# Moving the negation and bf16 high/low split of the attention row maxima from the Vector engine to GpSimd

A Trainium2 kernel in raw Bass, reviewed for correctness before it was run.

## The reference

~~~python
import numpy as np
import jax
import jax.numpy as jnp
def _softmax(x, axis=-1):
    return jax.nn.softmax(x, axis=axis)
def _gelu(x):
    return jax.nn.gelu(x, approximate=True)
def _silu(x):
    return jax.nn.silu(x)
def _sigmoid(x):
    return jax.nn.sigmoid(x)
def _layernorm(x, axis=-1, eps=1e-05):
    m = jnp.mean(x, axis=axis, keepdims=True)
    v = jnp.var(x, axis=axis, keepdims=True)
    return (x - m) / jnp.sqrt(v + eps)
def _scatter_add(tgt, idx, src, axis=0):
    return tgt.at[idx].add(src)
def _segment_sum(src, seg, n):
    return jax.ops.segment_sum(src, seg, n)
kernel_name = 'mk_hybrid_d1_jaxref_r4_9d0803'
def setup_inputs(seed: int=0):
    np.random.seed(seed)
    _w = jnp.asarray
    def _L0_attn_a_setup():
        import jax, jax.numpy as jnp
        import numpy as np
        HIDDEN = 256
        NUM_HEADS = 16
        NUM_KV = 4
        HEAD_DIM = HIDDEN // NUM_HEADS
        GROUPS = NUM_HEADS // NUM_KV
        SCALE = HEAD_DIM ** 0.5
        key = jax.random.key(seed)
        ks = jax.random.split(key, 9)
        s = 0.02
        B, N = (4, 512)
        return {'x': jax.random.normal(ks[0], (B, N, HIDDEN), dtype=jnp.float32), 'Wq': jax.random.normal(ks[1], (HIDDEN, NUM_HEADS * HEAD_DIM), dtype=jnp.float32) * s, 'bq': jnp.zeros((NUM_HEADS * HEAD_DIM,), dtype=jnp.float32), 'Wk': jax.random.normal(ks[2], (HIDDEN, NUM_KV * HEAD_DIM), dtype=jnp.float32) * s, 'bk': jnp.zeros((NUM_KV * HEAD_DIM,), dtype=jnp.float32), 'Wv': jax.random.normal(ks[3], (HIDDEN, NUM_KV * HEAD_DIM), dtype=jnp.float32) * s, 'bv': jnp.zeros((NUM_KV * HEAD_DIM,), dtype=jnp.float32), 'Wo': jax.random.normal(ks[4], (NUM_HEADS * HEAD_DIM, HIDDEN), dtype=jnp.float32) * s, 'bo': jnp.zeros((HIDDEN,), dtype=jnp.float32)}
    _L0_attn_a_in = _L0_attn_a_setup()
    def _L0_attn_b_setup():
        import jax, jax.numpy as jnp
        import numpy as np
        B, N, EMBED, HEADS = (1, 512, 256, 16)
        HD = EMBED // HEADS
        BASE = 10000.0
        EPS = 1e-05
        def _rope(t):
            d = t.shape[-1]
            n = t.shape[-2]
            inv_freq = 1.0 / BASE ** (jnp.arange(0, d, 2, dtype=jnp.float32) / d)
            pos = jnp.arange(n, dtype=jnp.float32)
            ang = pos[:, None] * inv_freq[None, :]
            cos = jnp.concatenate([jnp.cos(ang), jnp.cos(ang)], axis=-1)
            sin = jnp.concatenate([jnp.sin(ang), jnp.sin(ang)], axis=-1)
            t1, t2 = (t[..., :d // 2], t[..., d // 2:])
            rot = jnp.concatenate([-t2, t1], axis=-1)
            return t * cos + rot * sin
        key = jax.random.key(seed)
        ks = jax.random.split(key, 7)
        s = EMBED ** (-0.5)
        return {'x': jax.random.normal(ks[0], (B, N, EMBED), dtype=jnp.float32), 'Wq': jax.random.normal(ks[1], (EMBED, EMBED), dtype=jnp.float32) * s, 'Wk': jax.random.normal(ks[2], (EMBED, EMBED), dtype=jnp.float32) * s, 'Wv': jax.random.normal(ks[3], (EMBED, EMBED), dtype=jnp.float32) * s, 'Wo': jax.random.normal(ks[4], (EMBED, EMBED), dtype=jnp.float32) * s, 'Wg1': jax.random.normal(ks[5], (EMBED, HD), dtype=jnp.float32) * s, 'Wg2': jax.random.normal(ks[6], (HD, EMBED), dtype=jnp.float32) * HD ** (-0.5), 'ln_w': jnp.ones((EMBED,), dtype=jnp.float32), 'ln_b': jnp.zeros((EMBED,), dtype=jnp.float32)}
    _L0_attn_b_in = _L0_attn_b_setup()
    def _L0_ffn_setup():
        import jax, jax.numpy as jnp
        import numpy as np
        B, S, DIM = (4, 1024, 256)
        BASE_COUPLING = 0.1
        NUM_CYCLES = 3
        def _gelu(x):
            return jax.nn.gelu(x, approximate=False)
        def _coupling_net(h, w1, b1, w2, b2, w3, b3, w4, b4):
            h = _gelu(h @ w1 + b1)
            h = _gelu(h @ w2 + b2)
            h = _gelu(h @ w3 + b3)
            return jax.nn.sigmoid(h @ w4 + b4)
        def _global_net(h, w1, b1, w2, b2, w3, b3):
            h = _gelu(h @ w1 + b1)
            h = _gelu(h @ w2 + b2)
            return jax.nn.sigmoid(h @ w3 + b3)
        def _twist(x):
            o_r, o_i, p_r, p_i = jnp.split(x, 4, axis=-1)
            return jnp.concatenate([p_r, -p_i, -o_r, o_i], axis=-1)
        key = jax.random.key(seed)
        ks = jax.random.split(key, 9)
        d = DIM
        def w(k, fan_in, fan_out):
            return jax.random.normal(k, (fan_in, fan_out), dtype=jnp.float32) / np.sqrt(fan_in).astype(np.float32)
        inp = {'x': jax.random.normal(ks[0], (B, S, d), dtype=jnp.float32)}
        cn_dims = [(d, d), (d, d // 2), (d // 2, d // 4), (d // 4, 1)]
        for i, (a, b) in enumerate(cn_dims):
            inp[f'cn_w{i + 1}'] = w(ks[1 + i], a, b)
            inp[f'cn_b{i + 1}'] = jnp.zeros((b,), dtype=jnp.float32)
        gc_dims = [(d, d // 2), (d // 2, d // 4), (d // 4, 1)]
        for i, (a, b) in enumerate(gc_dims):
            inp[f'gc_w{i + 1}'] = w(ks[5 + i], a, b)
            inp[f'gc_b{i + 1}'] = jnp.zeros((b,), dtype=jnp.float32)
        inp['adaptive_range'] = jnp.full((1,), 0.2, dtype=jnp.float32)
        return inp
    _L0_ffn_in = _L0_ffn_setup()
    _d = {'L0_attn_a_x': _L0_attn_a_in['x'], 'L0_attn_a_Wq': _L0_attn_a_in['Wq'], 'L0_attn_a_bq': _L0_attn_a_in['bq'], 'L0_attn_a_Wk': _L0_attn_a_in['Wk'], 'L0_attn_a_bk': _L0_attn_a_in['bk'], 'L0_attn_a_Wv': _L0_attn_a_in['Wv'], 'L0_attn_a_bv': _L0_attn_a_in['bv'], 'L0_attn_a_Wo': _L0_attn_a_in['Wo'], 'L0_attn_a_bo': _L0_attn_a_in['bo'], 'L0_attn_b_Wq': _L0_attn_b_in['Wq'], 'L0_attn_b_Wk': _L0_attn_b_in['Wk'], 'L0_attn_b_Wv': _L0_attn_b_in['Wv'], 'L0_attn_b_Wo': _L0_attn_b_in['Wo'], 'L0_attn_b_Wg1': _L0_attn_b_in['Wg1'], 'L0_attn_b_Wg2': _L0_attn_b_in['Wg2'], 'L0_attn_b_ln_w': _L0_attn_b_in['ln_w'], 'L0_attn_b_ln_b': _L0_attn_b_in['ln_b'], 'L0_ffn_cn_w1': _L0_ffn_in['cn_w1'], 'L0_ffn_cn_b1': _L0_ffn_in['cn_b1'], 'L0_ffn_cn_w2': _L0_ffn_in['cn_w2'], 'L0_ffn_cn_b2': _L0_ffn_in['cn_b2'], 'L0_ffn_cn_w3': _L0_ffn_in['cn_w3'], 'L0_ffn_cn_b3': _L0_ffn_in['cn_b3'], 'L0_ffn_cn_w4': _L0_ffn_in['cn_w4'], 'L0_ffn_cn_b4': _L0_ffn_in['cn_b4'], 'L0_ffn_gc_w1': _L0_ffn_in['gc_w1'], 'L0_ffn_gc_b1': _L0_ffn_in['gc_b1'], 'L0_ffn_gc_w2': _L0_ffn_in['gc_w2'], 'L0_ffn_gc_b2': _L0_ffn_in['gc_b2'], 'L0_ffn_gc_w3': _L0_ffn_in['gc_w3'], 'L0_ffn_gc_b3': _L0_ffn_in['gc_b3'], 'L0_ffn_adaptive_range': _L0_ffn_in['adaptive_range']}
    _x0 = _d['L0_attn_a_x']
    _d['L0_attn_a_x'] = jax.random.normal(jax.random.fold_in(jax.random.key(seed), 1), (2, 2048, 256), dtype=_x0.dtype)
    del _x0
    return _d
def reference(L0_attn_a_x, L0_attn_a_Wq, L0_attn_a_bq, L0_attn_a_Wk, L0_attn_a_bk, L0_attn_a_Wv, L0_attn_a_bv, L0_attn_a_Wo, L0_attn_a_bo, L0_attn_b_Wq, L0_attn_b_Wk, L0_attn_b_Wv, L0_attn_b_Wo, L0_attn_b_Wg1, L0_attn_b_Wg2, L0_attn_b_ln_w, L0_attn_b_ln_b, L0_ffn_cn_w1, L0_ffn_cn_b1, L0_ffn_cn_w2, L0_ffn_cn_b2, L0_ffn_cn_w3, L0_ffn_cn_b3, L0_ffn_cn_w4, L0_ffn_cn_b4, L0_ffn_gc_w1, L0_ffn_gc_b1, L0_ffn_gc_w2, L0_ffn_gc_b2, L0_ffn_gc_w3, L0_ffn_gc_b3, L0_ffn_adaptive_range):
    def _L0_attn_a_ref(x, Wq, bq, Wk, bk, Wv, bv, Wo, bo):
        import jax, jax.numpy as jnp
        import numpy as np
        HIDDEN = 256
        NUM_HEADS = 16
        NUM_KV = 4
        HEAD_DIM = HIDDEN // NUM_HEADS
        GROUPS = NUM_HEADS // NUM_KV
        SCALE = HEAD_DIM ** 0.5
        B, N, _ = x.shape
        q = x @ Wq + bq
        k = x @ Wk + bk
        v = x @ Wv + bv
        q = q.reshape(B, N, NUM_HEADS, HEAD_DIM).transpose(0, 2, 1, 3)
        q = q.reshape(B, NUM_KV, GROUPS, N, HEAD_DIM).transpose(0, 2, 1, 3, 4)
        k = k.reshape(B, N, NUM_KV, HEAD_DIM).transpose(0, 2, 1, 3)
        v = v.reshape(B, N, NUM_KV, HEAD_DIM).transpose(0, 2, 1, 3)
        scores = jnp.einsum('bghnd,bhsd->bghns', q, k)
        attn = jax.nn.softmax(scores / SCALE, axis=-1)
        out = jnp.einsum('bghns,bhsd->bghnd', attn, v)
        out = out.transpose(0, 3, 1, 2, 4).reshape(B, N, NUM_HEADS * HEAD_DIM)
        return out @ Wo + bo
    def _L0_attn_b_ref(x, Wq, Wk, Wv, Wo, Wg1, Wg2, ln_w, ln_b):
        import jax, jax.numpy as jnp
        import numpy as np
        B, N, EMBED, HEADS = (1, 512, 256, 16)
        HD = EMBED // HEADS
        BASE = 10000.0
        EPS = 1e-05
        def _rope(t):
            d = t.shape[-1]
            n = t.shape[-2]
            inv_freq = 1.0 / BASE ** (jnp.arange(0, d, 2, dtype=jnp.float32) / d)
            pos = jnp.arange(n, dtype=jnp.float32)
            ang = pos[:, None] * inv_freq[None, :]
            cos = jnp.concatenate([jnp.cos(ang), jnp.cos(ang)], axis=-1)
            sin = jnp.concatenate([jnp.sin(ang), jnp.sin(ang)], axis=-1)
            t1, t2 = (t[..., :d // 2], t[..., d // 2:])
            rot = jnp.concatenate([-t2, t1], axis=-1)
            return t * cos + rot * sin
        b, n, _ = x.shape
        q = jax.nn.silu(x @ Wq)
        k = jax.nn.silu(x @ Wk)
        v = x @ Wv
        split = lambda t: t.reshape(b, n, HEADS, HD).transpose(0, 2, 1, 3)
        q, k, v = (split(q), split(k), split(v))
        q = _rope(q)
        k = _rope(k)
        energy = jnp.einsum('bhnd,bhmd->bhnm', q, k)
        mask = jnp.tril(jnp.ones((n, n), dtype=energy.dtype))
        energy = energy * mask
        out = jnp.einsum('bhnm,bhmd->bhnd', energy, v)
        out = out.transpose(0, 2, 1, 3).reshape(b, n, EMBED)
        gate = jax.nn.sigmoid(x @ Wg1 @ Wg2)
        out = out * gate
        mu = out.mean(axis=-1, keepdims=True)
        var = ((out - mu) ** 2).mean(axis=-1, keepdims=True)
        out = (out - mu) / jnp.sqrt(var + EPS) * ln_w + ln_b
        return out @ Wo
    def _L0_ffn_ref(x, cn_w1, cn_b1, cn_w2, cn_b2, cn_w3, cn_b3, cn_w4, cn_b4, gc_w1, gc_b1, gc_w2, gc_b2, gc_w3, gc_b3, adaptive_range):
        import jax, jax.numpy as jnp
        import numpy as np
        B, S, DIM = (4, 1024, 256)
        BASE_COUPLING = 0.1
        NUM_CYCLES = 3
        def _gelu(x):
            return jax.nn.gelu(x, approximate=False)
        def _coupling_net(h, w1, b1, w2, b2, w3, b3, w4, b4):
            h = _gelu(h @ w1 + b1)
            h = _gelu(h @ w2 + b2)
            h = _gelu(h @ w3 + b3)
            return jax.nn.sigmoid(h @ w4 + b4)
        def _global_net(h, w1, b1, w2, b2, w3, b3):
            h = _gelu(h @ w1 + b1)
            h = _gelu(h @ w2 + b2)
            return jax.nn.sigmoid(h @ w3 + b3)
        def _twist(x):
            o_r, o_i, p_r, p_i = jnp.split(x, 4, axis=-1)
            return jnp.concatenate([p_r, -p_i, -o_r, o_i], axis=-1)
        global_context = x.mean(axis=1, keepdims=True)
        gf = _global_net(global_context, gc_w1, gc_b1, gc_w2, gc_b2, gc_w3, gc_b3)
        out = x
        for _ in range(NUM_CYCLES):
            tf = _coupling_net(out, cn_w1, cn_b1, cn_w2, cn_b2, cn_w3, cn_b3, cn_w4, cn_b4)
            combined = 0.7 * gf + 0.3 * tf
            coupling = BASE_COUPLING + adaptive_range * (combined - 0.5) * 2.0
            out = out + coupling * _twist(out)
        return out
    x = L0_attn_a_x
    x = x + _L0_attn_a_ref(_layernorm(x, axis=-1), L0_attn_a_Wq, L0_attn_a_bq, L0_attn_a_Wk, L0_attn_a_bk, L0_attn_a_Wv, L0_attn_a_bv, L0_attn_a_Wo, L0_attn_a_bo)
    x = x + _L0_ffn_ref(_layernorm(x, axis=-1), L0_ffn_cn_w1, L0_ffn_cn_b1, L0_ffn_cn_w2, L0_ffn_cn_b2, L0_ffn_cn_w3, L0_ffn_cn_b3, L0_ffn_cn_w4, L0_ffn_cn_b4, L0_ffn_gc_w1, L0_ffn_gc_b1, L0_ffn_gc_w2, L0_ffn_gc_b2, L0_ffn_gc_w3, L0_ffn_gc_b3, L0_ffn_adaptive_range)
    x = x + _L0_attn_b_ref(_layernorm(x, axis=-1), L0_attn_b_Wq, L0_attn_b_Wk, L0_attn_b_Wv, L0_attn_b_Wo, L0_attn_b_Wg1, L0_attn_b_Wg2, L0_attn_b_ln_w, L0_attn_b_ln_b)
    x = x + _L0_ffn_ref(_layernorm(x, axis=-1), L0_ffn_cn_w1, L0_ffn_cn_b1, L0_ffn_cn_w2, L0_ffn_cn_b2, L0_ffn_cn_w3, L0_ffn_cn_b3, L0_ffn_cn_w4, L0_ffn_cn_b4, L0_ffn_gc_w1, L0_ffn_gc_b1, L0_ffn_gc_w2, L0_ffn_gc_b2, L0_ffn_gc_w3, L0_ffn_gc_b3, L0_ffn_adaptive_range)
    return x
_drawn_inputs = setup_inputs
def setup_inputs(seed=0):
    import zlib
    import numpy as np
    out = dict(_drawn_inputs(seed))
    spreads = {'L0_attn_a_bq': (0.0, 0.8),
     'L0_attn_a_bk': (0.0, 0.8),
     'L0_attn_a_bv': (0.0, 0.1),
     'L0_attn_a_bo': (0.0, 0.1),
     'L0_attn_b_ln_w': (1.0, 0.2),
     'L0_attn_b_ln_b': (0.0, 0.1),
     'L0_ffn_cn_b1': (0.0, 0.8),
     'L0_ffn_cn_b2': (0.0, 0.8),
     'L0_ffn_cn_b3': (0.0, 0.8),
     'L0_ffn_gc_b1': (0.0, 0.8),
     'L0_ffn_gc_b2': (0.0, 0.8)}
    factors = {'L0_attn_a_Wq': 8.0,
     'L0_attn_a_Wk': 8.0,
     'L0_attn_a_Wv': 8.0,
     'L0_ffn_cn_w1': 4.834,
     'L0_ffn_cn_w2': 5.05,
     'L0_ffn_cn_w3': 3.992,
     'L0_ffn_cn_w4': 4.475,
     'L0_ffn_gc_w1': 8.0,
     'L0_ffn_gc_w2': 8.0,
     'L0_ffn_gc_w3': 3.377}
    for name, (base, spread) in spreads.items():
        noise = np.random.default_rng([zlib.crc32(name.encode()), seed]).standard_normal(out[name].shape)
        drawn = base * np.exp(spread * noise) if base else spread * noise
        out[name] = jnp.asarray(drawn.astype(out[name].dtype))
    for name, factor in factors.items():
        out[name] = (out[name] * factor).astype(out[name].dtype)
    return out
~~~

## The kernel before

This version passed the check below.

Parts that the change does not touch are left out, as marked.

~~~python
from contextlib import ExitStack
import numpy as np
import concourse.bass as bass
from concourse import mybir
F32 = mybir.dt.float32
BF16 = mybir.dt.bfloat16
ACT = mybir.ActivationFunctionType
ALU = mybir.AluOpType
AX_X = mybir.AxisListType.X
P = 128
BATCH, SEQ, DIM = 2, 2048, 256
TOKENS = BATCH * SEQ
KT = DIM // P
CH = 512
NCH = TOKENS // CH
HEADS, KV_HEADS, HD = 16, 4, 16
GROUP = HEADS // KV_HEADS
KVD = KV_HEADS * HD
EPS = 1e-5
CPG = SEQ // CH
NKV = BATCH * KV_HEADS
STEPS = NKV * CPG
KTILES = SEQ // P
UNITS = KTILES * GROUP
QT = CH // P
KC = SEQ // CH
MAXU = GROUP * QT * KC
REDUCED = MAXU + 1
SWAPS = (MAXU // 2, MAXU // 2 + 2)
EARLY = (STEPS - KV_HEADS) * GROUP
HALF = P // 2
JP = GROUP // 2
COARSE = 4 * HD
FINE = 2 * HD
FINE_M = FINE + 2
STORED = 16 * KT
FREE = NCH - 2
BLOCK = MAXU // (NCH - FREE)
LOADED_MAX = 16 * 16
LOADED = 16 * (16 + 8)
CYCLES = 3
FN = CYCLES * NCH
AHEAD = 16
NEG = 2 * GROUP * QT
S_BANK, S_RING = 3, 4
GLOBAL_AT = (3, 8)
PAIRS = ((0, 0), (0, 1), (0, 2), (1, 0), (1, 1), (0, 3), (2, 0), (1, 2), (1, 3), (2, 1), (2, 2), (2, 3))
ORDER = tuple((pair[0], 2 * pair[1] + o) if pair else None for pair in PAIRS for o in range(2))
SLOTS = len(ORDER)
LAST = (CYCLES - 1) * NCH + 1
TAIL = BATCH * CPG // 2
TILES = TOKENS // P
TPB = SEQ // P
HPK = P // HD
def hybrid_block(nc, x, wq, bq, wk, bk, wv, bv, wo, bo, lq, lk, lv, lo, g1, g2, ln_w, ln_b,
                 c1, d1, c2, d2, c3, d3, c4, d4, e1, f1, e2, f2, e3, f3, ar,
                 ident_in, cos_in, sin_in, causal_in, head_in, diag_in, sign_in, out):
    with ExitStack() as ctx:
        def sb(name, shape, dt=F32):
            return ctx.enter_context(nc.sbuf_tensor(name, shape, dt))
        def sem(name):
            return ctx.enter_context(nc.semaphore(name))
        q_scr = nc.dram_tensor("q_scr", [STEPS, GROUP, 3, HD, CH], BF16, kind="Internal").ap()
        k_scr = nc.dram_tensor("k_scr", [NKV, 3, HD, SEQ], BF16, kind="Internal").ap()
        z_scr = nc.dram_tensor("z_scr", [2, CYCLES - 1, TOKENS], F32, kind="Internal").ap()
        o_scr = nc.dram_tensor("o_scr", [STEPS, GROUP, 32, CH], F32, kind="Internal").ap()
        inv_scr = nc.dram_tensor("inv_scr", [STEPS * GROUP, CH], F32, kind="Internal").ap()
        ps = ctx.enter_context(nc.psum_tensor("ps", [P, 8, CH], F32))
        X = sb("X", [P, TILES, DIM])
        YT = sb("YT", [P, KT, TOKENS])
# ... lines 71 to 106 left out
        first_weights = [
# ... lines 108 to 110 left out
            (bias[0:KVD, BK:BK + 1], col(bk)), (bias[KVD:P, BK:BK + 1], col(bk)),
            (bv_s[:], bv.rearrange("(a n) -> a n", a=1).broadcast_to((P, KVD))),
        ]
        weights = [
            (bo_s[:], bo.rearrange("(a n) -> a n", a=1).broadcast_to((P, DIM))),
            (bias[:, D2:D2 + 1], col(d2)), (bias[0:64, D3:D3 + 1], col(d3)), (bias[64:P, D3:D3 + 1], col(d3)),
            (bias[:, D4:D4 + 1], col(d4).broadcast_to((P, 1))),
            (bias[:, F1:F1 + 1], col(f1)), (bias[0:64, F2:F2 + 1], col(f2)),
            (bias[:, F3:F3 + 1], col(f3).broadcast_to((P, 1))),
            (bias[:, AR:AR + 1], col(ar).broadcast_to((P, 1))),
            (bias[:, SG:SG + 1], sign_in),
            (wo_s[:], tiled(wo)), (c1_s[:], tiled(c1)), (c2_s[:], tiled(c2)), (c3_s[:], c3),
# ... lines 123 to 126 left out
            (cos_s[:], cos_in.rearrange("(t p) e -> p t e", p=P)),
            (sin_s[:], sin_in.rearrange("(t p) e -> p t e", p=P)),
            (causal[:], causal_in), (head[:], head_in),
            (diag[:], diag_in.rearrange("p (h e) -> p h e", h=HEADS)),
        ]
        for at_, v in ((D1, d1), (LW, ln_w), (LB, ln_b)):
            for kt in range(KT):
                weights.append((bias[:, at_ + kt:at_ + kt + 1], col(v[kt * P:(kt + 1) * P])))
        xn = sb("xn", [P, 2, 4, DIM])
        bn6 = sb("bn6", [P, 2, 4, 6])
        moments = sb("moments", [P, NCH, 4, 2])
        var4 = sb("var4", [P, NCH, 4])
        norm4 = sb("norm4", [P, NCH, 2, 4])
        root4, shift4 = norm4[:, :, 0, :], norm4[:, :, 1, :]
        eps4 = sb("eps4", [P, 4])
        mhalf4 = sb("mhalf4", [P, 4])
        minus4 = sb("minus4", [P, 4])
        one4 = sb("one4", [P, 2, 4])
        z_tok = sb("z_tok", [P, 2, NCH, 4])
        z_end = sb("z_end", [P, NCH, 4])
        c_tok = sb("c_tok", [P, 2, 2, 4])
        prod4 = sb("prod4", [P, 2, 4])
        ab4 = sb("ab4", [P, 2, 2, 4])
        own4 = sb("own4", [P, NCH, 2, 4])
        own1 = sb("own1", [P, NCH, 2, 4])
        turn4 = sb("turn4", [P, NCH, 2, 4])
        c_end = sb("c_end", [P, 2, 4])
        mix4 = sb("mix4", [P, 2, 2, 2, 4])
        v4 = sb("v4", [P, NCH, 2, 4])
        u4 = sb("u4", [P, NCH, 2, 4])
        vals = sb("vals", [P, NKV, KTILES, 32])
        den = sb("den", [P, CH])
        den_last = sb("den_last", [P, (P - EARLY) * CH // P])
        o_sb = sb("o_sb", [P, 2, CH])
        mx = sb("mx", [P, 2, MAXU])
        mxq = sb("mxq", [P, GROUP * QT])
        negq = sb("negq", [P, NEG], BF16)
        negt = sb("negt", [P, NEG], BF16)
        gmc = sb("gmc", [P, KT, NCH])
        gm = sb("gm", [P, KT, BATCH])
        gh1 = sb("gh1", [P, BATCH])
        gh2 = sb("gh2", [64, BATCH])
        gth = sb("gth", [P, BATCH])
        cb = sb("cb", [P, BATCH])
        WORK = 13 * 1024
        work = sb("work", [P, WORK])
        at = [0]
        def take(*shape, dt=F32):
            n = int(np.prod(shape))
            words = n if dt == F32 else n // 2
            ap = work[:, at[0]:at[0] + words]
            at[0] += words
            assert at[0] <= WORK, at[0]
            if dt != F32:
                ap = ap.bitcast(dt)
            names = "abcd"[:len(shape)]
            return ap.rearrange(f"p ({' '.join(names)}) -> p {' '.join(names)}", **dict(zip(names, shape)))
        qkf_a = take(2, 3, CH)
        part_a = take(2, 3, 3, CH, dt=BF16)
        projections_end = at[0]
        qkf_last = sb("qkf_b", [P, 3, CH])
        qkf_b = [take(3, CH), qkf_last[:]]
        part_b = sb("part_b", [P, 2, 3, 3, CH], BF16)
        def qkf(c):
            return qkf_a[:, c % 2] if c < CPG else qkf_b[c % 2]
        def part(c, pt):
            return (part_a if c < CPG else part_b)[:, c % 2, pt]
        at[0] = 0
        kb, qb = take(2, SEQ, dt=BF16), take(2, JP, CH, dt=BF16)
        kc, qc = take(2, SEQ, dt=BF16), take(2, JP, CH, dt=BF16)
        vst = take(2, KTILES, 32)
        at[0] = max(at[0], projections_end, WORK - 2 * SEQ)
        ka, qa = take(2, SEQ, dt=BF16), take(2, JP, CH, dt=BF16)
# ... lines 200 to 233 left out
        names = """id_ld w0_ld w_ld consts cols c_dve c_tw n_bn n_mv n_ve n_rs n_sm n_sh n_sp n_xn n_t n_y n_bo
            p_mm p_act p_res p_mid p_low p_val v_ones kb_ones a_mm a_max
            nm_hi nm_low nm_t m_ld qk_mm exp_ok pv_mm o_ev v_st den_ld den_inv inv_st o_norm o_mm
            o_res w_gt w_ge w_gm w_gs f_csum f_sum f_g f_ga f_cb f_h1 f_a1 f_h2 f_a2 f_h3 f_a3 f_z f_th f_cs f_tw f_up f_out f_as f_d z_st f_pre f_pa f_co f_ze f_c3 f_cm f_mx f_u f_v
            l_par l_vz l_ys l_qk l_vg l_silu l_v l_gate l_rt l_rope l_t l_kt l_qt l_qx l_e l_em
            l_o l_s l_sx l_oe l_ot l_r l_bn l_mv l_ve l_rs l_n l_y l_ye l_w l_x
            y_st """.split()
        S = {n: sem(n) for n in names}
        (id_ld, w0_ld, w_ld, consts, cols, c_dve, c_tw, n_bn, n_mv, n_ve, n_rs, n_sm, n_sh, n_sp, n_xn, n_t, n_y, n_bo,
         p_mm, p_act, p_res, p_mid, p_low, p_val, v_ones, kb_ones, a_mm, a_max,
         nm_hi, nm_low, nm_t, m_ld, qk_mm, exp_ok, pv_mm, o_ev, v_st, den_ld, den_inv, inv_st, o_norm, o_mm,
         o_res, w_gt, w_ge, w_gm, w_gs, f_csum, f_sum, f_g, f_ga, f_cb, f_h1, f_a1, f_h2, f_a2, f_h3, f_a3, f_z, f_th, f_cs, f_tw, f_up, f_out, f_as, f_d, z_st, f_pre, f_pa, f_co, f_ze, f_c3, f_cm, f_mx, f_u, f_v,
         l_par, l_vz, l_ys, l_qk, l_vg, l_silu, l_v, l_gate, l_rt, l_rope, l_t, l_kt, l_qt, l_qx, l_e, l_em,
# ... lines 247 to 326 left out
        def _(sp):
# ... lines 328 to 353 left out
            def load_fine(p, s, done):
                for g in range(2):
                    for r, (q_part, k_part) in enumerate(((0, 2), (2, 0))):
                        row = g * HALF + r * HD
                        sp.dma_start(qc[row:row + HD, p],
                                     q_scr[s, g:GROUP:2, q_part].rearrange("j d n -> d j n")).then_inc(done[p], 16)
                        sp.dma_start(kc[row:row + HD, p], k_scr[kv_of(s), k_part]).then_inc(done[p], 16)
            def load_scores(p, s):
# ... lines 362 to 369 left out
            def store(c, pt, done):
                b, c4 = c // CPG, c % CPG
                sp.wait_ge(done, (3 if pt == 0 else 1) * (c + 1))
                sp.dma_start(k_scr[b * KV_HEADS:(b + 1) * KV_HEADS, pt, :, ch(c4)],
                             part(c, pt)[0:64, 2, :]).then_inc(k_st[pt][buffer_of(c)], 16)
# ... lines 375 to 402 left out
            def next_maxima(s, p):
                sp.wait_ge(nm_t, s + 2)
                load_negated(1 - p)
            def refill_max(s, p):
# ... lines 407 to 411 left out
            def refill(s, p):
                load_scores(p, s + 2)
            sp.wait_ge(nm_t, 1)
            load_negated(0)
            refill_max(0, 0)
# ... lines 417 to 435 left out
            def load_inverses(c):
                for kt in range(KT):
                    r = (c * KV_HEADS + 2 * kt) * GROUP
                    sp.dma_start(a_inv[:, c % 2, kt, :],
                                 inv_scr[r:r + 2 * GROUP, :].rearrange("j (a n) -> j a n", a=1)
                                 .broadcast_to((2 * GROUP, HD, CH))).then_inc(o_ld[c % 2], 16)
            for p in range(2):
                sp.wait_ge(o_st[p], 16 * (STEPS // 2 - 1))
# ... lines 444 to 467 left out
            def by_token(k, y, q):
# ... lines 469 to 476 left out
                sp.dma_start(z_tok[:, y, own, :].rearrange("p c t -> p (c t)"),
                             tokens.rearrange("(x p) -> p x", p=P), allow_slow_non_contiguous=True).then_inc(zt_ld[q], 16)
            for k in range(2):
                for pair in PAIRS:
# ... lines 481 to 487 left out
        def _(pe):
            mm = pe.matmul
            def turn_rows(st, c, kt):
                g = st * NCH + c
                if st == 0:
                    wait(pe, n_y, 2 * c + kt if c > FREE else 2 * (c - 2) + kt + 1)
                elif st == 2:
                    pe.wait_ge(n_y, 2 * (g - 2) + kt + 1)
# ... lines 496 to 537 left out
            def max_mm(i, p, x):
                s = 2 * i + p
                g, kc_, qt, jp = x % 2, x // 2 % KC, x // 2 // KC % QT, x // 2 // KC // QT
                if x == 0:
                    pe.wait_ge(qa_ld[p], LOADED_MAX * (i + 1))
                wait(pe, a_max, REDUCED * s + after_of[x])
                rows = slice(g * HALF, g * HALF + COARSE)
                mm(ps[:, bank_of[x], :], qa[rows, p, jp, qt * P:(qt + 1) * P], ka[rows, p, kc_ * CH:(kc_ + 1) * CH],
                   start=True, stop=True).then_inc(a_mm, 1)
            def out_projection(c):
                if c == 0:
                    pe.wait_ge(a_max, REDUCED * STEPS - 1)
                    pe.wait_ge(w_ld, 16 * len(weights))
                if c == NCH - 1:
# ... lines 552 to 560 left out
            def sums(s, p, t):
                pe.wait_ge(exp_ok, UNITS * s + GROUP * (t + 1))
                if t == 0:
                    pe.wait_ge(v_st, s + 1)
# ... lines 565 to 568 left out
                m.then_inc(pv_mm, 1)
            def step(i, p, ahead, before=True):
                s = 2 * i + p
                def maxima(*those):
# ... lines 573 to 578 left out
                def scores(t, jp):
# ... lines 580 to 585 left out
                    if u == 0:
                        pe.wait_ge(m_ld, 16 * 2 * QT * (s + 1))
                    for g in range(2):
                        rows = slice(g * HALF, g * HALF + FINE_M)
                        mm(ps[:, S_BANK + (u + g) % S_RING, :], kc[rows, p, t * P:(t + 1) * P], qc[rows, p, jp, :],
                           start=False, stop=True).then_inc(qk_mm, 1)
                pe.wait_ge(qb_ld[p], LOADED * (i + 1))
                for t in range(KTILES):
# ... lines 594 to 819 left out
            def rows(n):
                pe.wait_ge(l_oe, n + 1)
                pe.wait_ge(l_silu, min(n + 3, TILES) if isinstance(n, int) else n + 3)
                for kt in range(KT):
                    m = pe.transpose(ps[:, 0, kt * P:(kt + 1) * P], o_t[:, kt, :], ident[:])
                m.then_inc(l_ot, 1)
            def norm_turn(n, p):
                pe.wait_ge(l_n, n + 1)
                pe.wait_ge(l_oe, min(n + 2, TILES) if isinstance(n, int) else n + 2)
                wait(pe, l_ye, n)
                for kt in range(KT):
# ... lines 831 to 874 left out
        def _(act):
# ... lines 876 to 920 left out
            def collect(s, i, p):
                act.wait_ge(pv_mm, KTILES * (s + 1))
                wait(act, o_st[p], 16 * i)
                act.copy(o_sb[:, p, :], ps[:, 7, :]).then_inc(o_ev, 1)
            def step(i, p, before=True):
                s = 2 * i + p
                for t in range(KTILES):
# ... lines 928 to 1141 left out
        def _(dve):
            dve.memset(eps4[:], EPS).then_inc(consts, 1)
            dve.memset(mhalf4[:], -0.5).then_inc(consts, 1)
            dve.memset(minus4[:], -1.0).then_inc(consts, 1)
            dve.memset(one4[:, 0, :], 1.0)
            dve.memset(one4[:, 1, :], 0.0)
# ... lines 1148 to 1163 left out
            def scaled(st, c):
# ... lines 1165 to 1167 left out
                for t in range(4):
                    m = dve.tensor_scalar(xn[:, c % 2, t], X[:, 4 * c + t, :], moments[:, c, t, 0:1], root4[:, c, t:t + 1],
                                          ALU.subtract, ALU.mult)
                m.then_inc(n_xn, 1)
            def chunk_sum(k, v):
# ... lines 1173 to 1177 left out
            def batch_coupling(k, b):
                dve.wait_ge(f_ga, 6 * k + 3 * b + 3)
                dve.tensor_scalar(cb[:, b:b + 1], gth[:, b:b + 1], coup[:, 3:4], coup[:, 2:3], ALU.mult, ALU.add).then_inc(f_cb, 1)
                dve.wait_ge(f_cb, 2 * k + b + 1)
            def put_values(c):
                b = c // CPG
                dve.wait_ge(p_mm, 4 * (c + 1))
                dve.tensor_tensor(vals[:, b * KV_HEADS:(b + 1) * KV_HEADS, 4 * (c % CPG):4 * (c % CPG) + 4, 0:HD]
                                  .rearrange("p g t d -> p t g d"),
                                  ps[:, value_bank(c), 0:4 * KVD].rearrange("p (t g d) -> p t g d", t=4, g=KV_HEADS),
                                  bv_s[:].rearrange("p (a g d) -> p a g d", a=1, g=KV_HEADS).broadcast_to((P, 4, KV_HEADS, HD)),
                                  ALU.add).then_inc(p_val, 1)
            def residue(c):
                dve.wait_ge(p_act, 3 * (c + 1))
                dve.tensor_tensor(qkf(c), qkf(c), part(c, 0), ALU.subtract).then_inc(p_res, 1)
            def low(c):
                dve.wait_ge(p_mid, c + 1)
                if c not in (CPG, CPG + 1):
                    stored(dve, 2, c - 2)
                dve.tensor_tensor(part(c, 2), qkf(c), part(c, 1), ALU.subtract).then_inc(p_low, 1)
            dve.wait_ge(v_ones, 1)
            for c in range(2):
                dve.wait_ge(x_ld[c], 16)
                moments_of(0, c)
            for c in range(2):
                scaled(0, c)
            dve.wait_ge(x_ld[2], 16)
            moments_of(0, 2)
            dve.wait_ge(w0_ld, 16 * len(first_weights))
            for c in range(FREE):
                scaled(0, c + 2)
                if c + 3 < NCH:
                    dve.wait_ge(x_ld[c + 3], 16)
                    moments_of(0, c + 3)
                residue(c)
                put_values(c)
                low(c)
            dve.wait_ge(w_ld, 16 * len(weights))
            dve.tensor_scalar(ct_s[:, 0, :], c1_s[:, 1, :], bias[:, SG:SG + 1], -1.0, ALU.mult, ALU.mult).then_inc(c_tw, 1)
            dve.tensor_scalar(ct_s[:, 1, :], c1_s[:, 0, :], bias[:, SG:SG + 1], None, ALU.mult).then_inc(c_tw, 1)
            dve.tensor_copy(w4_s[0:64, 0:1], last_c[0:64, 0:1])
            dve.tensor_copy(w4_s[64:P, 1:2], last_c[64:P, 0:1])
            dve.tensor_copy(c4_s[:], last_c[:, 0:1].broadcast_to((P, P))).then_inc(cols, 1)
            dve.tensor_copy(e3_s[:], last_c[0:64, 1:2].broadcast_to((64, P))).then_inc(cols, 2)
            dve.tensor_scalar(half_b[:, 0:1], bias[:, D4:D4 + 1], 0.5, None, ALU.mult)
            dve.tensor_scalar(half_b[:, 1:2], bias[:, F3:F3 + 1], 0.5, None, ALU.mult).then_inc(c_dve, 1)
            dve.memset(coup[:, 2:3], 0.1)
            dve.tensor_scalar(coup[:, 1:2], bias[:, AR:AR + 1], 0.3, None, ALU.mult)
            dve.tensor_scalar(coup[:, 3:4], bias[:, AR:AR + 1], 0.7, None, ALU.mult).then_inc(c_dve, 1)
            def row_maxima(s, p):
                dve.wait_ge(a_max, REDUCED * (s + 1) - 1)
                dve.tensor_reduce(mxq[:], mx[:, p].rearrange("p (a b) -> p a b", b=KC), AX_X, ALU.max).then_inc(a_max, 1)
            def negated_high(s, last=False):
                dve.wait_ge(a_max, REDUCED * (s + 1) + (0 if last else 1))
                wait(dve, nm_t, s)
                dve.tensor_scalar(negq[:].rearrange("p (g r a) -> p g r a", g=2, r=2)[:, :, 0, :],
                                  mxq[:].rearrange("p (g a) -> p g a", g=2), -1.0, None, ALU.mult).then_inc(nm_hi, 1)
            def negated_low(s):
                dve.wait_ge(nm_hi, s + 1)
                parts = negq[:].rearrange("p (g r a) -> p g r a", g=2, r=2)
                dve.scalar_tensor_tensor(out=parts[:, :, 1, :], in0=mxq[:].rearrange("p (g a) -> p g a", g=2), scalar=-1.0,
                                         in1=parts[:, :, 0, :], op0=ALU.mult, op1=ALU.subtract).then_inc(nm_low, 1)
            def negated_turn(s):
                dve.wait_ge(nm_low, s + 1)
                wait(dve, m_ld, 16 * 2 * QT * s)
                dve.transpose(negt[:], negq[:]).then_inc(nm_t, 1)
            def maxima(s, p, before=True):
                for x in range(MAXU):
                    at_ = (x % 2 * JP * QT + x // 2 // KC) * KC + x // 2 % KC
                    dve.wait_ge(a_mm, MAXU * s + x + 1)
                    dve.tensor_reduce(mx[:, p, at_:at_ + 1], ps[:, bank_of[x], :], AX_X, ALU.max).then_inc(a_max, 1)
                    if not before and x % BLOCK == 20:
                        put_values(FREE + x // BLOCK)
                    if before:
                        if x == 0:
                            row_maxima(s - 1, 1 - p)
                        if x == 1:
                            negated_high(s - 1)
                        if x == 2:
                            negated_low(s - 1)
                        if x == 3:
                            negated_turn(s - 1)
            maxima(0, 0, before=False)
            maxima(1, 1)
            maxima(2, 0)
            maxima(3, 1)
            with dve.Fori(2, STEPS // 2) as i:
                maxima(2 * i, 0)
                maxima(2 * i + 1, 1)
            row_maxima(STEPS - 1, 1)
            negated_high(STEPS - 1, last=True)
            negated_low(STEPS - 1)
            negated_turn(STEPS - 1)
            dve.wait_ge(den_ld, 16)
            dve.reciprocal(den[0:EARLY], den[0:EARLY]).then_inc(den_inv, 1)
            def normalised(c):
                dve.wait_ge(o_ld[c % 2], 16 * 2 * KT * (c // 2 + 1))
                dve.tensor_tensor(a_in[:, c % 2], a_in[:, c % 2], a_inv[:, c % 2], ALU.mult).then_inc(o_norm, 1)
            def add_attention(c):
                dve.wait_ge(o_mm, c + 1)
                for h in range(2):
                    own = slice(4 * c + 2 * h, 4 * c + 2 * h + 2)
                    m = dve.tensor_tensor(X[:, own, :], ps[:, last_bank(c, h), :].rearrange("p (t n) -> p t n", t=2), X[:, own, :],
                                          ALU.add)
                m.then_inc(o_res, 1)
                dve.wait_ge(o_res, c + 1)
            def last_inverses():
                dve.wait_ge(den_ld, 32)
                dve.reciprocal(den_last[:], den_last[:]).then_inc(den_inv, 1)
            dve.wait_ge(n_bo, NCH)
            for c in range(NCH - 1):
                normalised(c)
                if c >= 1:
                    add_attention(c - 1)
                    moments_of(1, c - 1)
                if 2 <= c < 4:
                    scaled(1, c - 2)
            add_attention(NCH - 2)
            moments_of(1, NCH - 2)
            scaled(1, 2)
            chunk_sum(0, 0)
            last_inverses()
            scaled(1, 3)
            chunk_sum(0, 1)
            scaled(1, 4)
            normalised(NCH - 1)
            chunk_sum(0, 2)
            scaled(1, 5)
# ... lines 1306 to 1312 left out
            def feed_forward(k):
                base = k * FN
                def update(n):
                    y, c = ORDER[n]
                    p, done = updates(n) % 2, k * 2 * NCH + updates(n + 1)
                    by = cs[:, updates(n) % 4, :].rearrange("p (a n) -> p a n", a=1).broadcast_to((P, KT, CH))
                    own, at_ = YT[:, :, ch(c)], first_bank(n)
                    dve.wait_ge(f_cs, done)
                    if y == 1:
                        dve.wait_ge(f_h1, k * 2 * NCH + firsts(n + 1))
                        dve.tensor_tensor(own, by, summed(c), ALU.mult)
                        dve.tensor_tensor(tw[:, p], ps[:, at_:at_ + KT, :], by, ALU.mult).then_inc(f_tw, 1)
                    else:
                        dve.tensor_tensor(tw[:, p], own, by, ALU.mult).then_inc(f_tw, 1)
                    dve.wait_ge(f_tw, done)
                    dve.tensor_tensor(summed(c), summed(c), tw[:, p], ALU.add).then_inc(f_up, 1)
                    if y == 1:
                        dve.tensor_tensor(own, ps[:, at_:at_ + KT, :], own, ALU.subtract).then_inc(f_d, 1)
                def last_coupling(q):
                    b, own, done = q // 2, slice(2 * q, 2 * q + 2), k * NCH // 2 + q + 1
                    by = c_end[:].rearrange("p c (a t) -> p c a t", a=1).broadcast_to((P, 2, 2, 4))
                    dve.wait_ge(f_ze, done)
                    dve.tensor_scalar(c_end[:], z_end[:, own, :], coup[:, 1:2], cb[:, b:b + 1], ALU.mult, ALU.add).then_inc(f_c3, 1)
                    dve.wait_ge(f_c3, done)
                    dve.wait_ge(f_pre, done)
                    dve.tensor_tensor(mix4[:, 0], own4[:, own], by, ALU.mult)
                    dve.tensor_tensor(mix4[:, 1], turn4[:, own], by, ALU.mult).then_inc(f_cm, 1)
                    dve.wait_ge(f_cm, done)
                    dve.tensor_tensor(v4[:, own], own1[:, own], mix4[:, 1], ALU.subtract)
                    dve.tensor_tensor(u4[:, own], turn4[:, own], mix4[:, 0], ALU.add).then_inc(f_mx, 1)
                def joined(c):
# ... lines 1344 to 1346 left out
                    for t in range(4):
                        m = dve.tensor_scalar(X[:, 4 * c + t, :], X[:, 4 * c + t, :], v4[:, c, 0, t:t + 1], v4[:, c, 1, t:t + 1],
                                              ALU.mult, ALU.add)
                    m.then_inc(f_v, 1)
                    dve.wait_ge(f_v, done)
                    for q, of, op in ((0, 2, ALU.add), (1, 3, ALU.subtract), (2, 0, ALU.subtract), (3, 1, ALU.add)):
                        m = dve.tensor_tensor(quarters[:, :, q, :], quarters[:, :, q, :], turned_x[c % 2][:, :, of, :], op)
                    m.then_inc(f_out, 1)
# ... lines 1355 to 1420 left out
            def mask(n, i):
# ... lines 1422 to 1424 left out
                dve.tensor_tensor(e_m[:, i], ps[:, 3 + i, :].rearrange("p (a n) -> p a n", n=P),
                                  causal[:].rearrange("p (a n) -> p a n", a=1).broadcast_to((P, 2 * KT, P)),
                                  ALU.mult).then_inc(l_em, 1)
            def state(n, reset):
                dve.wait_ge(l_s, n + 1)
# ... lines 1430 to 1432 left out
                else:
                    dve.tensor_tensor(s_x.rearrange("p k n -> p (k n)"), ps[:, 2, 0:DIM],
                                      diag[:].rearrange("p h d -> p (h d)"), ALU.mult).then_inc(l_sx, 1)
            def gated(n, p):
                dve.wait_ge(l_gate, n + 1)
                dve.wait_ge(l_ot, n + 1)
                dve.scalar_tensor_tensor(out=o_r[:, p, :], in0=gate[:, p, :], scalar=1.0, in1=ps[:, 0, 0:DIM],
                                         op0=ALU.add, op1=ALU.mult).then_inc(l_r, 1)
                dve.wait_ge(l_r, n + 1)
                dve.bn_stats(stats[:], o_r[:, p, :]).then_inc(l_bn, 1)
            def variance(n, p):
                dve.bn_aggr(mv[:, p, :], stats[:]).then_inc(l_mv, 1)
                dve.wait_ge(l_mv, n + 1)
                dve.tensor_scalar(var_e[:, p:p + 1], mv[:, p, 1:2], EPS, None, ALU.add).then_inc(l_ve, 1)
            def normalise(n, p):
                wait(dve, l_y, n - 1)
                dve.wait_ge(l_rs, n + 1)
                dve.tensor_scalar(o_n[:, p, :], o_r[:, p, :], mv[:, p, 0:1], rstd[:, p:p + 1],
                                  ALU.subtract, ALU.mult).then_inc(l_n, 1)
            def residual(n):
                dve.wait_ge(l_w, n + 1)
# ... lines 1454 to 1503 left out
        def _(pool):
            def root(st, c):
# ... lines 1506 to 1508 left out
                pool.tensor_tensor(var4[:, c], moments[:, c].rearrange("p t a -> p a t")[:, 1, :], eps4[:], ALU.add).then_inc(n_ve, 1)
                if st >= 1:
                    pool.tensor_tensor(shift4[:, c], moments[:, c].rearrange("p t a -> p a t")[:, 0, :], minus4[:],
                                       ALU.mult).then_inc(n_sm, 1)
                pool.wait_ge(n_ve, g + 1)
                pool.tensor_tensor(root4[:, c], var4[:, c], mhalf4[:], ALU.pow).then_inc(n_rs, 1)
                if st >= 1:
                    pool.wait_ge(n_rs, g + 1)
                    pool.wait_ge(n_sm, g - NCH + 1)
                    pool.tensor_tensor(shift4[:, c], shift4[:, c], root4[:, c], ALU.mult).then_inc(n_sh, 1)
            def add_bias(c):
                pool.wait_ge(n_xn, c + 1)
                pool.tensor_tensor(X[:, tiles(c), :], X[:, tiles(c), :],
                                   bo_s[:].rearrange("p (a n) -> p a n", a=1).broadcast_to((P, 4, DIM)), ALU.add).then_inc(n_bo, 1)
            def residue(c):
                pool.wait_ge(p_act, 3 * (c + 1))
                pool.tensor_tensor(qkf(c), qkf(c), part(c, 0), ALU.subtract).then_inc(p_res, 1)
            def low(c):
                pool.wait_ge(p_mid, c + 1)
                stored(pool, 2, c - 2)
                pool.tensor_tensor(part(c, 2), qkf(c), part(c, 1), ALU.subtract).then_inc(p_low, 1)
            pool.wait_ge(consts, 4)
            for c in range(NCH):
                root(0, c)
            pool.wait_ge(n_rs, NCH)
            for pt in range(3):
                for c in (CPG - 2, CPG - 1):
                    stored(pool, pt, c)
            pool.wait_ge(p_low, CPG)
            pool.memset(kc[FINE:FINE_M], 1.0).then_inc(kb_ones, 1)
            pool.memset(kc[HALF + FINE:HALF + FINE_M], 1.0).then_inc(kb_ones, 1)
            pool.wait_ge(kb_ones, 2)
            def values(s, p):
                wait(pool, pv_mm, KTILES * (s - 1))
                pool.tensor_copy(vst[:, p].rearrange("p t d -> p (t d)"),
                                 vals[:, kv_of(s)].rearrange("p t d -> p (t d)")).then_inc(v_st, 1)
            pool.wait_ge(p_val, CPG)
            values(0, 0)
            values(1, 1)
            for c in range(FREE, NCH):
                residue(c)
                low(c)
            pool.wait_ge(w_ld, 16 * len(weights))
            pool.wait_ge(nm_t, 1)
            for c in range(NCH):
                add_bias(c)
            pool.wait_ge(p_val, NCH)
            pool.wait_ge(n_bo, NCH)
            with pool.Fori(1, STEPS // 2) as i:
                values(2 * i, 0)
                values(2 * i + 1, 1)
            for c in range(NCH):
                root(1, c)
            def token_parts(k, q):
                b, own, done = q // 2, slice(2 * q, 2 * q + 2), 4 * (k * NCH // 2 + q)
                whole = (P, 2, 2, 4)
                pool.wait_ge(zt_ld[q], 16 * 2 * (k + 1))
                pool.wait_ge(f_cb, 2 * k + b + 1)
                pool.wait_ge(n_sh, 2 * k * NCH + 2 * q + 2)
                wait(pool, f_mx, k * NCH // 2)
                pool.tensor_tensor(c_tok[:], z_tok[:, :, own, :], coup[:, 1:2].rearrange("p (a b c) -> p a b c", a=1, b=1)
                                   .broadcast_to(whole), ALU.mult).then_inc(f_co, 1)
                pool.wait_ge(f_co, done + 1)
                pool.tensor_tensor(c_tok[:], c_tok[:], cb[:, b:b + 1].rearrange("p (a b c) -> p a b c", a=1, b=1)
                                   .broadcast_to(whole), ALU.add).then_inc(f_co, 1)
                pool.wait_ge(f_co, done + 2)
                pool.tensor_tensor(prod4[:], c_tok[:, 0], c_tok[:, 1], ALU.mult)
                pool.tensor_tensor(ab4[:, 1], c_tok[:, 0], c_tok[:, 1], ALU.add).then_inc(f_co, 1)
                pool.wait_ge(f_co, done + 3)
                pool.tensor_tensor(ab4[:, 0], one4[:, 0:1, :].broadcast_to((P, 2, 4)), prod4[:], ALU.subtract).then_inc(f_co, 1)
                pool.wait_ge(f_co, done + 4)
                alpha, beta = (ab4[:, i].rearrange("p c (a t) -> p c a t", a=1).broadcast_to(whole) for i in range(2))
                pool.tensor_tensor(own4[:, own], norm4[:, own], alpha, ALU.mult).then_inc(f_pa, 1)
                pool.tensor_tensor(turn4[:, own], norm4[:, own], beta, ALU.mult)
                pool.wait_ge(f_pa, done // 4 + 1)
                pool.tensor_tensor(own1[:, own], own4[:, own], one4[:].rearrange("p (a b) t -> p a b t", a=1).broadcast_to(whole),
                                   ALU.add).then_inc(f_pre, 1)
            for q in range(2):
                token_parts(0, q)
            def columns(n, p):
                if isinstance(n, int):
                    pool.wait_ge(n_y, 2 * min(2 * NCH + n // 4 + 1, 3 * NCH))
                wait(pool, l_vg, n - 1)
                pool.tensor_copy(y_st8[:, p], YT[:, :, bass.ds(n * P, P)]).then_inc(l_ys, 1)
            def output_root(n, p):
                pool.wait_ge(l_ve, n + 1)
                wait(pool, l_n, n - 1)
                pool.tensor_tensor(rstd[:, p:p + 1], var_e[:, p:p + 1], mhalf4[:, 0:1], ALU.pow).then_inc(l_rs, 1)
            def spread(c):
                g = 2 * NCH + c
                by = [norm4[:, c, i].rearrange("p (t n) -> p t n", n=1).broadcast_to((P, 4, DIM)) for i in range(2)]
                pool.wait_ge(n_sh, g - NCH + 1)
                pool.wait_ge(n_t, 2 * (g - 1))
                pool.tensor_tensor(xn[:, c % 2], X[:, tiles(c), :], by[0], ALU.mult).then_inc(n_sp, 1)
                pool.wait_ge(n_sp, c + 1)
                pool.tensor_tensor(xn[:, c % 2], xn[:, c % 2], by[1], ALU.add).then_inc(n_xn, 1)
# ... lines 1605 to 1639 left out
_INS = ['L0_attn_a_x', 'L0_attn_a_Wq', 'L0_attn_a_bq', 'L0_attn_a_Wk', 'L0_attn_a_bk', 'L0_attn_a_Wv',
# ... lines 1641 to 1645 left out
def shape_constants():
    f = np.float32
    inv_freq = (f(1.0) / f(10000.0) ** (np.arange(0, HD, 2, dtype=f) / f(HD))).astype(f)
    ang = (np.arange(SEQ, dtype=f)[:, None] * inv_freq[None, :]).astype(f)
    feature = np.arange(P)[:, None]
    return {
# ... lines 1652 to 1662 left out
def kernel(**inputs):
# ... lines 1664 to 1670 left out
    for name, a in named.items():
        arrays[f"in_{name}_dram"] = a
        args.append(nc.dram_tensor(f"in_{name}_dram", a.shape, _mybir.dt.from_np(a.dtype), kind="ExternalInput").ap())
    args.append(nc.dram_tensor("out_0_dram", (BATCH, SEQ, DIM), F32, kind="ExternalOutput").ap())
# ... lines 1675 to 1678 left out
~~~

## The change

The Vector engine is busy with the row maxima during attention, so the two small operations that turn `mxq` into negated high and low bf16 parts move to GpSimd. A new function `negated_parts` writes the high part, keeps an exact fp32 negation in a new buffer `mxn`, and subtracts the two to get the low part. The Vector engine keeps the reduction and the 32×32 transpose, which now runs at `x == 4` of the following step. `row_maxima` waits on `nm_low` so that `mxq` is not overwritten while GpSimd still reads it.

~~~diff
--- before.py
+++ after.py
@@ -159,8 +159,9 @@
         den_last = sb("den_last", [P, (P - EARLY) * CH // P])
         o_sb = sb("o_sb", [P, 2, CH])
         mx = sb("mx", [P, 2, MAXU])
         mxq = sb("mxq", [P, GROUP * QT])
+        mxn = sb("mxn", [P, GROUP * QT])
         negq = sb("negq", [P, NEG], BF16)
         negt = sb("negt", [P, NEG], BF16)
         gmc = sb("gmc", [P, KT, NCH])
         gm = sb("gm", [P, KT, BATCH])
@@ -1225,19 +1226,10 @@
             dve.tensor_scalar(coup[:, 1:2], bias[:, AR:AR + 1], 0.3, None, ALU.mult)
             dve.tensor_scalar(coup[:, 3:4], bias[:, AR:AR + 1], 0.7, None, ALU.mult).then_inc(c_dve, 1)
             def row_maxima(s, p):
                 dve.wait_ge(a_max, REDUCED * (s + 1) - 1)
+                wait(dve, nm_low, s)
                 dve.tensor_reduce(mxq[:], mx[:, p].rearrange("p (a b) -> p a b", b=KC), AX_X, ALU.max).then_inc(a_max, 1)
-            def negated_high(s, last=False):
-                dve.wait_ge(a_max, REDUCED * (s + 1) + (0 if last else 1))
-                wait(dve, nm_t, s)
-                dve.tensor_scalar(negq[:].rearrange("p (g r a) -> p g r a", g=2, r=2)[:, :, 0, :],
-                                  mxq[:].rearrange("p (g a) -> p g a", g=2), -1.0, None, ALU.mult).then_inc(nm_hi, 1)
-            def negated_low(s):
-                dve.wait_ge(nm_hi, s + 1)
-                parts = negq[:].rearrange("p (g r a) -> p g r a", g=2, r=2)
-                dve.scalar_tensor_tensor(out=parts[:, :, 1, :], in0=mxq[:].rearrange("p (g a) -> p g a", g=2), scalar=-1.0,
-                                         in1=parts[:, :, 0, :], op0=ALU.mult, op1=ALU.subtract).then_inc(nm_low, 1)
             def negated_turn(s):
                 dve.wait_ge(nm_low, s + 1)
                 wait(dve, m_ld, 16 * 2 * QT * s)
                 dve.transpose(negt[:], negq[:]).then_inc(nm_t, 1)
@@ -1250,13 +1242,9 @@
                         put_values(FREE + x // BLOCK)
                     if before:
                         if x == 0:
                             row_maxima(s - 1, 1 - p)
-                        if x == 1:
-                            negated_high(s - 1)
-                        if x == 2:
-                            negated_low(s - 1)
-                        if x == 3:
+                        if x == 4:
                             negated_turn(s - 1)
             maxima(0, 0, before=False)
             maxima(1, 1)
             maxima(2, 0)
@@ -1264,10 +1252,8 @@
             with dve.Fori(2, STEPS // 2) as i:
                 maxima(2 * i, 0)
                 maxima(2 * i + 1, 1)
             row_maxima(STEPS - 1, 1)
-            negated_high(STEPS - 1, last=True)
-            negated_low(STEPS - 1)
             negated_turn(STEPS - 1)
             dve.wait_ge(den_ld, 16)
             dve.reciprocal(den[0:EARLY], den[0:EARLY]).then_inc(den_inv, 1)
             def normalised(c):
@@ -1541,8 +1527,19 @@
             def values(s, p):
                 wait(pool, pv_mm, KTILES * (s - 1))
                 pool.tensor_copy(vst[:, p].rearrange("p t d -> p (t d)"),
                                  vals[:, kv_of(s)].rearrange("p t d -> p (t d)")).then_inc(v_st, 1)
+            def negated_parts(s, last=False):
+                parts = negq[:].rearrange("p (g r a) -> p g r a", g=2, r=2)
+                pool.wait_ge(a_max, REDUCED * (s + 1) + (0 if last else 1))
+                wait(pool, nm_t, s)
+                minus = minus4[:, 0:1].broadcast_to((P, GROUP * QT))
+                pool.tensor_tensor(parts[:, :, 0, :], mxq[:].rearrange("p (g a) -> p g a", g=2),
+                                   minus.rearrange("p (g a) -> p g a", g=2), ALU.mult).then_inc(nm_hi, 1)
+                pool.tensor_tensor(mxn[:], mxq[:], minus, ALU.mult).then_inc(nm_hi, 1)
+                pool.wait_ge(nm_hi, 2 * (s + 1))
+                pool.tensor_tensor(parts[:, :, 1, :], mxn[:].rearrange("p (g a) -> p g a", g=2), parts[:, :, 0, :],
+                                   ALU.subtract).then_inc(nm_low, 1)
             pool.wait_ge(p_val, CPG)
             values(0, 0)
             values(1, 1)
             for c in range(FREE, NCH):
@@ -1553,11 +1550,15 @@
             for c in range(NCH):
                 add_bias(c)
             pool.wait_ge(p_val, NCH)
             pool.wait_ge(n_bo, NCH)
+            negated_parts(0)
             with pool.Fori(1, STEPS // 2) as i:
+                negated_parts(2 * i - 1)
                 values(2 * i, 0)
+                negated_parts(2 * i)
                 values(2 * i + 1, 1)
+            negated_parts(STEPS - 1, last=True)
             for c in range(NCH):
                 root(1, c)
             def token_parts(k, q):
                 b, own, done = q // 2, slice(2 * q, 2 * q + 2), 4 * (k * NCH // 2 + q)
~~~

## The check

The check is the build for the chip, then a run in the instruction-level simulator with its race detector on. The run must end, and the outputs must be finite and agree with the reference within bounds. The ways it can end:

A. it passes
B. a data race: two accesses to the same memory (SBUF, PSUM or DRAM) that nothing orders, a PSUM bank conflict among them
C. a semaphore race: a wait that different increments can meet, or an increment or clear that is not ordered with a wait and can change what the wait sees
D. deadlock or hang: instructions wait on each other for ever, whether the build finds the cycle, the simulator stops, or the run times out
E. NaN or inf turns up in an output or on the way
F. wrong values: finite, but they differ from the reference by more than the check allows
G. a read of memory that was never written or still holds another tile's data, or an access out of bounds
H. the build refuses the kernel: no space, an operand or instruction that the hardware rules do not allow, or a check of the builder such as low-precision accumulation
I. the chip stops the program with an error

## The review, before the run

**Constants.** `MAXU` is 4·4·4 = 64, `REDUCED` is 65 and `STEPS` is 32.

**`a_max` counts, safe.** `maxima(0)` gives 64 increments. In step 1, `x == 0` gives 65 and `row_maxima(0)` gives 66. `negated_parts(0)` waits for 65·1 + 1 = 66. For s = 1 the value is 131 = 65·2 + 1. The last step has no following `x == 0`, so 65·32 with `last=True` is right.

**`mxq`, safe.** The Vector engine writes it and GpSimd reads it behind the `a_max` wait. The next write is held by `wait(dve, nm_low, s)`. The `nm_low` increment sits on GpSimd's last operation, which itself waited for both readers of `mxq` through `nm_hi`.

**`negq`, safe.** GpSimd writes it after `wait(pool, nm_t, s)`, so the transpose of step s-1 has read it. The transpose waits for `nm_low` ≥ s+1.

**`mxn` and the high part, safe.** Two `nm_hi` increments per step meet `pool.wait_ge(nm_hi, 2 * (s + 1))` before the subtraction. Reuse of `mxn` is covered by the same `nm_t` chain.

**Trip coverage, safe.** `negated_parts(0)`, then 2i-1 and 2i for i = 1..15, then 31, covers 0..31 once each and in order.

**Shapes, dtypes, space.** `minus4` column 0 is broadcast to 16 and split as 2×8, matching `parts[:, :, r, :]`. GpSimd already mixes fp32 and bf16 in `low`. No operand is in PSUM. `mxn` costs 64 bytes per partition. The `consts` wait precedes all GpSimd work, so `minus4` is written.

**Numerics, safe.** -m minus bf16(-m) is the same low part as before.

**Least trusted: where `negated_parts(0)` stands in the GpSimd stream.** Before it, unchanged by the diff, stand:

`pool.wait_ge(w_ld, 16 * len(weights))`
`pool.wait_ge(nm_t, 1)`
the `add_bias` loop
`pool.wait_ge(p_val, NCH)` and `pool.wait_ge(n_bo, NCH)`

The hunk offsets confirm that the `nm_t` wait survives. The first GpSimd hunk ends at the old `for c in range(FREE, NCH):`. The next begins at `for c in range(NCH):`, and the four lines between are untouched.

The producer of `nm_t` is `negated_turn`, through `dve.transpose(negt[:], negq[:]).then_inc(nm_t, 1)`. Its first call is in `maxima(1, 1)` at `x == 4`, and it begins with `dve.wait_ge(nm_low, s + 1)`, that is `nm_low` ≥ 1.

After the change, only the last operation of `negated_parts` increments `nm_low`. Its first call follows `pool.wait_ge(nm_t, 1)` in GpSimd's own program order.

- GpSimd holds at `nm_t` ≥ 1 with `nm_t` = 0.
- The Vector engine holds at `nm_low` ≥ 1 with `nm_low` = 0.
- SP holds at `sp.wait_ge(nm_t, 1)` before `load_negated(0)`, so `m_ld` never rises.
- PE holds at its `m_ld` wait for the scores of step 0, or earlier on `a_max`. ScalarE then gets no scores.

No other visible line increments `nm_t` or `nm_low`, and every shown increment of these two lies inside the cycle. In the old version the Vector engine made `nm_low` itself, so GpSimd could wait for `nm_t` before starting the bias additions. With the producer moved behind that wait, the wait depends on its own successor.

The stop comes in step 1, before any new buffer is reused. A race in the new code therefore has no chance to appear first. A refusal of the broadcast operand or lack of SBUF would come earlier, but nothing points to either.

Chances: A 3%, B 1%, C 1%, D 92%, E 0%, F 1%, G 0%, H 2%, I 0%.

Forecast: D.

## The result

The version deadlocked.

~~~text
DeadlockException: Deadlock detected!
simulate(): machine quiescent with 44 timeline(s) still parked — deadlock:
  core 0 I-11842: parked on SemWait { wait: SyncWait { sync_type: semaphore, id: 130, ant_name: Some("nm_t"), wait_mode: sem_ge_imm, wait_value: Some(1), wait_reg: None }, receive_overhead_ns: 8 }
  core 0 I-1222: parked on DeviceAcquire { device: Engine { engine: PE, component: WAIT_STAGE }, role: OTHER, parts: DeviceParts { mask: 65535, mode: 0 } }
  core 0 I-1222: parked on SemWait { wait: SyncWait { sync_type: semaphore, id: 127, ant_name: Some("a_max"), wait_mode: sem_ge_imm, wait_value: Some(71), wait_reg: None }, receive_overhead_ns: 29 }
  core 0 I-1224: parked on DeviceAcquire { device: Engine { engine: PE, component: WAIT_STAGE }, role: OTHER, parts: DeviceParts { mask: 65535, mode: 0 } }
  core 0 I-1226: parked on DeviceAcquire { device: Engine { engine: PE, component: WAIT_STAGE }, role: OTHER, parts: DeviceParts { mask: 65535, mode: 0 } }
  core 0 I-1228: parked on DeviceAcquire { device: Engine { engine: PE, component: WAIT_STAGE }, role: OTHER, parts: DeviceParts { mask: 65535, mode: 0 } }
  core 0 I-1230: parked on DeviceAcquire { device: Engine { engine: PE, component: WAIT_STAGE }, role: OTHER, parts: DeviceParts { mask: 65535, mode: 0 } }
  core 0 I-1232: parked on DeviceAcquire { device: Engine { engine: PE, component: WAIT_STAGE }, role: OTHER, parts: DeviceParts { mask: 65535, mode: 0 } }
  core 0 I-1234: parked on DeviceAcquire { device: Engine { engine: PE, component: WAIT_STAGE }, role: OTHER, parts: DeviceParts { mask: 65535, mode: 0 } }
  core 0 I-1236: parked on DeviceAcquire { device: Engine { engine: PE, component: WAIT_STAGE }, role: OTHER, parts: DeviceParts { mask: 65535, mode: 0 } }
  core 0 I-307: parked on SemWait { wait: SyncWait { sync_type: semaphore, id: 130, ant_name: Some("nm_t"), wait_mode: sem_ge_imm, wait_value: Some(1), wait_reg: None }, receive_overhead_ns: 0 }
  core 0 I-6396: parked on SemWait { wait: SyncWait { sync_type: semaphore, id: 143, ant_name: Some("w_gt"), wait_mode: sem_ge_imm, wait_value: Some(1), wait_reg: None }, receive_overhead_ns: 8 }
  core 0 I-6398: parked on DeviceAcquire { device: Engine { engine: Activation, component: WAIT_STAGE }, role: OTHER, parts: DeviceParts { mask: 65535, mode: 0 } }
  core 0 I-6399: parked on DeviceAcquire { device: Engine { engine: Activation, component: WAIT_STAGE }, role: OTHER, parts: DeviceParts { mask: 65535, mode: 0 } }
[cut]
~~~

## The repair

A later version passed the same check. Against the failing version:

~~~diff
--- before.py
+++ after.py
@@ -1539,25 +1539,25 @@
                 pool.wait_ge(nm_hi, 2 * (s + 1))
                 pool.tensor_tensor(parts[:, :, 1, :], mxn[:].rearrange("p (g a) -> p g a", g=2), parts[:, :, 0, :],
                                    ALU.subtract).then_inc(nm_low, 1)
             pool.wait_ge(p_val, CPG)
             values(0, 0)
             values(1, 1)
             for c in range(FREE, NCH):
                 residue(c)
                 low(c)
+            negated_parts(0)
             pool.wait_ge(w_ld, 16 * len(weights))
             pool.wait_ge(nm_t, 1)
             for c in range(NCH):
                 add_bias(c)
             pool.wait_ge(p_val, NCH)
             pool.wait_ge(n_bo, NCH)
-            negated_parts(0)
             with pool.Fori(1, STEPS // 2) as i:
                 negated_parts(2 * i - 1)
                 values(2 * i, 0)
                 negated_parts(2 * i)
                 values(2 * i + 1, 1)
             negated_parts(STEPS - 1, last=True)
             for c in range(NCH):
                 root(1, c)
             def token_parts(k, q):
~~~

## Which parts matter

Each of these was run through the same check:

- only the part of the repair at lines 1548 to 1548 (from `pool.wait_ge(w_ld, 16 * len(weights))`) of the failing version: failed with a data race ("RaceCondition: Single-core race (core 0) / READ(mxn) without proper synchronization with prior op WRITE(mxn) which is Pool instruction #42, but this READ is only synchronized with Pool instructions through #40. / Prior Instruction I-11867 :  PL TensorTensor out=[dt.float32@mxn_set:[[16, 128], [1, 16]]] in=[dt.float32@mxq_set:[[16, 128], [1, 16]], dt.float32@minus4_set:[[4, 128], [0, 16]]] op=AluOpType.mult  update:S[nm_hi]++1")
- only the part of the repair at lines 1554 to 1554 (from `negated_parts(0)`) of the failing version: deadlocked, as before

## Why

**The fault.** The first `nm_t` increment needs work that stands below GpSimd's own wait for it.

In GpSimd's stream the order is `pool.wait_ge(w_ld, 16 * len(weights))`, `pool.wait_ge(nm_t, 1)`, the `add_bias` loop, the `p_val` and `n_bo` waits, then `negated_parts(0)`. In the Vector engine's stream, `negated_turn(0)` first runs `dve.wait_ge(nm_low, s + 1)` and then `dve.transpose(negt[:], negq[:]).then_inc(nm_t, 1)`.

So GpSimd waits for `nm_t` ≥ 1. Its shown producer, the Vector engine, waits above that increment for `nm_low` ≥ 1. The shown producer of `nm_low` is the subtraction in `negated_parts(0)`, below GpSimd's wait.

Before the change the Vector engine raised `nm_low` itself, so the same `pool.wait_ge(nm_t, 1)` could be met. The diff leaves that line alone and moves the producer beneath it.

**The tool's message.** In the printed part of the list, two parked instructions wait for `nm_t` ≥ 1. The shown code has two such waits that can be reached: GpSimd's, and `sp.wait_ge(nm_t, 1)` above `load_negated(0)`.

A third parked instruction waits for `a_max` ≥ 71, next to entries for PE. The count agrees:

- Step 0 gives 64 increments.
- In step 1, `x == 0` gives 65 and `row_maxima(0, 0)` gives 66.
- `x` = 1 to 4 gives 67 to 70.
- `negated_turn(0)` follows at `x == 4` and holds.

The reduction at `x == 5`, which would make 71, stands behind it. The PE is therefore a victim, not part of the cause.

**The repair.** It has two lines, and both are needed.

*The added `negated_parts(0)` above `pool.wait_ge(w_ld, ...)`* breaks the cycle: the high part, the low part and `nm_low` are made before GpSimd waits for `nm_t`. Run alone, it gets past that wait but fails with a race on `mxn`.

The reason is that `negated_parts(0)` then runs twice. The first call leaves `nm_hi` at 2. In the second call `pool.wait_ge(nm_hi, 2 * (s + 1))` asks for 2 again and is already met, so nothing orders the second write of `mxn` before its read.

The message fits this: the read is synchronised through Pool instruction #40, and the write is #42. `pool.wait_ge(n_bo, NCH)` closes the last bias addition. The high part and the `mxn` write are the next two operations, which is the same gap of two. The absolute numbers cannot be counted from the printed code.

*The deleted second call* removes that duplicate. Run alone, the deletion still deadlocks, because no step-0 call is left and the later calls stay behind the unmet wait.

Together the two lines cure the fault by changing the order of the work. They do not quiet a check.

**Not involved.** The buffer `mxn`, `wait(dve, nm_low, s)` in `row_maxima`, the transpose at `x == 4`, the three operations of `negated_parts` and its calls inside and after the loop all stay as they were in the passing version.

**Not settled.** The parked Vector instruction is in the cut part of the list, if it is listed at all. The wait on `w_gt` beside the Activation entries cannot be traced, since its producer is left out. Deleting `pool.wait_ge(nm_t, 1)` instead was not run.

## On a chip

By the code the chip would hang as well, since GpSimd and the Vector engine each run their own stream in order and no increment outside the cycle is shown. The Trainium skill, "Debugging Trainium Hangs", lists an unsatisfiable set of semaphore waits among the causes of kernel hangs. Not run on a chip.

## The review in hindsight

The forecast and the cause were right. The deciding step was to read the unchanged lines above the new call and ask who makes `nm_t`: "GpSimd holds at `nm_t` ≥ 1 with `nm_t` = 0" against "The Vector engine holds at `nm_low` ≥ 1 with `nm_low` = 0". The review also used the hunk offsets to confirm that the `nm_t` wait was still there, which closed one way the cycle could have been absent.

It placed the stop in step 1 at `x == 4`, and the parked wait for `a_max` ≥ 71 agrees with that. It left open whether the PE would stop on `m_ld` or "earlier on `a_max`". Its own count, carried on from 66 to 70, shows how far the Vector engine gets, but the left-out order of the PE's stream and `after_of` would have been needed to decide between the two.

"ScalarE then gets no scores" is not confirmed. The printed list shows a wait on `w_gt` beside the Activation entries. This concerns only a victim of the cycle.

## What to carry to other kernels

When a producer moves to another engine, read that engine's stream above the new place and ask of every wait there whether its increment depends on what was moved. A wait that was harmless while another engine did the work can become a wait for the engine's own later instruction. When a call that raises counted semaphores is moved, remove the old call too: the duplicate here left a later wait already met and gave a race.
